# Multi-head attention with residual, then a top-two mixture-of-experts feed-forward layer

A Trainium2 kernel in raw Bass, and a series of changes to it. Each change is traced through the code, then its result is given.

The attention part runs one slot per batch on every engine, in a software pipeline of several batches whose middle slots sit in a `Fori` loop. `pool` normalises a batch and splits it and its context into bf16 pieces in `parts`; `sp` stores these to `pd` in DRAM and reloads them as the stacked rows of `qs` and `ks`. `pe` multiplies those rows for maxima and scores, `act` takes exponentials, and the vector engine takes the maxima, scales the outputs and routes tokens to experts. The expert part then walks tiles of routed rows with split bf16 weights held in `W`. All order between engines and DMAs comes from explicit semaphores, with most targets computed from the batch or tile number.

## The inputs

The reference program's inputs, by name, type and shape:

~~~text
x: float32 [16, 128, 512]
ctx_2048: float32 [16, 128, 512]
itok_B_779_1933: int32 [16]
L0_ffn_gate_w: float32 [8, 512]
L0_ffn_w1: float32 [8, 1024, 512]
L0_ffn_w2: float32 [8, 512, 1024]
L0_ffn_w3: float32 [8, 1024, 512]
~~~

## The kernel

This version passes the check below. Parts that the changes do not touch are left out, as marked.

~~~python
from contextlib import ExitStack
import numpy as np
import concourse.bass as bass
from concourse import mybir
ALU = mybir.AluOpType
ACT = mybir.ActivationFunctionType
F32 = mybir.dt.float32
BF16 = mybir.dt.bfloat16
I32 = mybir.dt.int32
U32 = mybir.dt.uint32
AX_X = mybir.AxisListType.X
P = 128
LOOP_FIRST, LOOP_LAST = 2, 6
LEAD = 5
ENGINE_STEPS = {"prep": 14, "z": 4, "route_a": 6, "route_b": 5}
class Batch:
    def __init__(self, pair, parity, low, high):
        self.pair, self.parity = pair, parity
        self.low, self.high = low, high
    @property
    def n(self):
        return self.pair * 2 + self.parity
    def plus(self, k):
        p = self.parity + k
        return Batch(self.pair + p // 2, p % 2, self.low + k, self.high + k)
    def within(self, first, last):
        inside = first <= self.low and self.high <= last
        assert inside or self.high < first or self.low > last
        return inside
class Steps:
    def __init__(self, wait, sem, index, each):
        self.wait, self.sem, self.index, self.each, self.done = wait, sem, index, each, 0
    def step(self, instruction):
        self.done += 1
        instruction.then_inc(self.sem, 1)
        self.wait(self.sem, self.index * self.each + self.done)
    def end(self):
        assert self.done == self.each, (self.done, self.each)
def build(nc, x, ctx_kv, lengths, wpack, gate_t, out):
    B, HD, L = x.shape
    LK = ctx_kv.shape[2]
    H = 8
    DH = HD // H
    E, _, WLEN = wpack.shape
    D = L
    I = WLEN // (3 * D // P)
    KD, KI = D // P, I // P
    assert WLEN == KD * I * 2 + KI * D and HD == P and L == LK == 512
    SCALE = 1.0 / (64 ** 0.5 * float(np.log(20)))
    EPS = 1e-5
    TOK = B * P
    REG = TOK + P
    T = (2 * TOK + E * (P - 1)) // P
    CH = 1024
    NCH = WLEN // CH
    KROWS, MROW = 6 * DH, 6 * DH
    pd = nc.dram_tensor("parts_dram", [B, 2, P, 6, L], BF16, kind="Internal").ap()
    zs = nc.dram_tensor("slots_dram", [E * REG, D], F32, kind="Internal").ap()
    ys = nc.dram_tensor("expert_out_dram", [T * P, D], F32, kind="Internal").ap()
    sums_dram = nc.dram_tensor("sums_dram", [B, H, L], F32, kind="Internal").ap()
    recips_dram = nc.dram_tensor("recips_dram", [B, H, L], F32, kind="Internal").ap()
    maxima_dram = nc.dram_tensor("maxima_dram", [B, 2, H * L], BF16, kind="Internal").ap()
    with ExitStack() as cx:
        def sb(name, shape, dt):
            return cx.enter_context(nc.sbuf_tensor(name, shape, dt))
        def pb(name, shape, dt=F32):
            return cx.enter_context(nc.psum_tensor(name, shape, dt))
        def sem(name):
            return cx.enter_context(nc.semaphore(name))
        xres = sb("xres", [P, B, L], F32)
        W = sb("W", [P, 2 * 2 * WLEN], BF16)
        stage = sb("stage", [P, 2, CH], F32)
# ... lines 73 to 81 left out
        U = sb("U", [P, 11264], F32)
# ... lines 83 to 139 left out
        xT = U[:, 1024:2048].bitcast(BF16).rearrange("p (b s k t) -> p b s k t", b=2, s=2, k=KD)
        act_g = U[:, 2048:3072]
        hbuf = U[:, 3072:4096]
        hT = U[:, 4096:6144].bitcast(BF16).rearrange("p (b s k t) -> p b s k t", b=2, s=2, k=KI)
        yb = U[:, 6144:7168].rearrange("p (b d) -> p b d", b=2)
        gb = U[:, 7168:11264].rearrange("p (b a d) -> p b a d", b=4, a=2)
        sc = [pb(f"scores{i}", [P, 512]) for i in range(2)]
        p1 = [pb(f"rows{i}", [P, 1024]) for i in range(2)]
        ob = pb("heads_out", [P, 512])
        misc = pb("misc", [P, 512])
        up = [[p1[0][:, 0:512], p1[1][:, 0:512]], [p1[0][:, 512:1024], p1[1][:, 512:1024]]]
        hTp = [sc[0], sc[1]]
        names = """setup numbered consts rows_set gate_in len_in ln_ready sb_ready chain table_chain prep_steps z_steps
            route_a_steps route_b_steps pd_out sums_out rec_out m_out den_in rec_in m_in cv_in p1_ready p1_used scores_ready
            exp_done pv_done og_ready vt_ps vt_ready u_ready us_ready r_ready t_ready x1_ready x1_kept zt_ps zt_ready
            gate_ready gate_used mask_ready rank_ready rank_used idx_ready rec_ready st1_steps
            st2_steps st1_ready st2_ready prep_done z_ready mt_ready m_steps m_ready chunk_steps w_ready
            tab_ready zero_out tiles_done xt_ps xt_hi xt_lo up_ready silu_done h_ready ht_ps ht_hi ht_lo
            yb_ready pool_held dve_held sp_held gexp_ready gate_w_ready comb_steps comb_done out_done attn_done routed cnt_ready zero_ready""".split()
        S = {n: sem(n) for n in names}
        loads = [sem(f"loads{i}") for i in range(2)]
        st_in = [[sem(f"stack{i}{j}") for j in range(2)] for i in range(2)]
        slots_out = [sem(f"slots_out{i}") for i in range(2)]
        w_in = [sem(f"w_in{i}") for i in range(2)]
        xrow_in = [sem(f"xrow_in{i}") for i in range(2)]
        y_out = [sem(f"y_out{i}") for i in range(2)]
        g_in = [sem(f"g_in{i}") for i in range(4)]
        def slots(engine, body):
            for b in range(-3, 2 * LOOP_FIRST):
                body(Batch(b // 2, b % 2, b, b))
            with engine.Fori(LOOP_FIRST, LOOP_LAST) as i:
                for par in range(2):
                    body(Batch(i, par, 2 * LOOP_FIRST + par, 2 * LOOP_LAST - 2 + par))
            for b in range(2 * LOOP_LAST, B + 2):
                body(Batch(b // 2, b % 2, b, b))
        N_CONST = 10
        block = cx.enter_context(nc.Block())
        @block.sync
        def _(sp):
            sp.dma_start(len_i[:, :], lengths.partition_broadcast(P)).then_inc(S["len_in"], 16)
            sp.dma_start(gw[:, :, :], gate_t.rearrange("(k p) e -> p k e", p=P)).then_inc(S["gate_in"], 16)
            sp.wait_ge(S["consts"], N_CONST)
            def reload(b, half_h):
                heads = slice(4 * half_h, 4 * half_h + 4)
                for n, stacked in enumerate((qs, ks)):
                    sp.dma_start(stacked[0:KROWS, b.parity, heads, :],
                                 pd[bass.ds(b.n, 1), n, 4 * DH * half_h:4 * DH * (half_h + 1)].rearrange(
                                     "o (h d) c q -> (o d c) h q", h=4)).then_inc(st_in[b.parity][half_h], 16)
            def store_parts(b, n):
                dst = pd[bass.ds(b.n, 1), n].rearrange("o p c q -> (o p) c q")
                src = parts[:, b.parity]
                for first, count, part in ((0, 3, 0), (3, 2, 1), (5, 1, 2)):
                    values = src[:, 0:count, :] if n == 0 else \
                        src[:, 3 + part:4 + part, :].to_broadcast([P, count, L])
                    sp.dma_start(dst[:, first:first + count, :], values).then_inc(S["pd_out"], 16)
            def slot(b):
                nb = b.plus(1)
                if nb.within(0, B - 1):
                    if b.within(1, B):
                        sp.wait_ge(S["scores_ready"], b.n * 32)
                    reload(nb, 1)
                lb = b.plus(3)
                if lb.within(0, B - 1):
                    if b.within(-1, B):
                        sp.wait_ge(S["prep_done"], b.n + 2)
                    sp.dma_start(xres[:, bass.ds(lb.n, 1), :], x[bass.ds(lb.n, 1)].rearrange("o p q -> p o q")) \
                        .then_inc(loads[lb.parity], 16)
                    sp.dma_start(cin[:, lb.parity, :], ctx_kv[bass.ds(lb.n, 1)].rearrange("o p q -> p (o q)")) \
                        .then_inc(loads[lb.parity], 16)
                pv, pbt = b.plus(-1), b.plus(2)
                behind, ahead2 = pv.within(0, B - 1), pbt.within(0, B - 1)
                if ahead2:
                    sp.wait_ge(S["prep_steps"], (b.n + 2) * ENGINE_STEPS["prep"] + 10)
                    store_parts(pbt, 0)
                if behind:
                    sp.wait_ge(S["og_ready"], b.n * 2)
                    for g in range(2):
                        sp.dma_start(sums_dram[bass.ds(pv.n, 1), 4 * g:4 * g + 4].rearrange("o h q -> (o h) q"),
                                     og[16:113:32, g, :]).then_inc(S["sums_out"], 16)
                    sp.wait_ge(S["sums_out"], b.n * 32)
                    sp.dma_start(den[:, :], sums_dram[bass.ds(pv.n, 1)].rearrange("o h (p f) -> (o h p) f", f=32)) \
                        .then_inc(S["den_in"], 16)
                if ahead2:
                    sp.wait_ge(S["prep_done"], b.n + 3)
                    store_parts(pbt, 1)
                if behind:
                    sp.wait_ge(S["rec_ready"], b.n)
                    sp.dma_start(recips_dram[bass.ds(pv.n, 1)].rearrange("o h (p f) -> (o h p) f", f=32),
                                 rden[:, :]).then_inc(S["rec_out"], 16)
                    sp.wait_ge(S["rec_out"], b.n * 16)
                    sp.nop().then_inc(S["sp_held"], 1)
                    if b.within(2, B):
                        sp.wait_ge(S["r_ready"], b.n - 1)
                    sp.dma_start(r8[:, :], recips_dram[bass.ds(pv.n, 1)].rearrange("o h q -> (o h) q")) \
                        .then_inc(S["rec_in"], 16)
                if ahead2:
                    sp.wait_ge(S["pd_out"], b.n * 96 + 288)
                    sp.nop().then_inc(S["sp_held"], 1)
                    if b.within(0, B - 1):
                        sp.wait_ge(S["scores_ready"], b.n * 32 + 16)
                    reload(pbt, 0)
                if nb.within(0, B - 1):
                    sp.wait_ge(S["m_ready"], b.n + 2)
                    sp.dma_start(maxima_dram[bass.ds(nb.n, 1)].rearrange("o s (c q) -> c (o s) q", q=P),
                                 mrow[:, :, :]).then_inc(S["m_out"], 16)
                    sp.wait_ge(S["m_out"], b.n * 16 + 32)
                    sp.dma_start(qs[MROW:MROW + 2, nb.parity],
                                 maxima_dram[bass.ds(nb.n, 1)].rearrange("o s (h q) -> (o s) h q", h=H)) \
                        .then_inc(S["m_in"], 16)
                if pbt.within(0, B - 1):
                    if nb.within(0, B - 1):
                        sp.wait_ge(S["vt_ps"], b.n + 2)
                    sp.dma_start(cv[:, :], ctx_kv[bass.ds(pbt.n, 1)].rearrange("o p q -> p (o q)")) \
                        .then_inc(S["cv_in"], 16)
# ... lines 254 to 259 left out
            for i in range(2):
                sp.wait_ge(slots_out[i], 32 * (B // 2))
            sp.wait_ge(S["tab_ready"], 1)
            def load_tile(t, par):
                r = sp.value_load(tab[0:1, 0, bass.ds(t, 1)], min_val=0, max_val=E * REG - P)
                sp.dma_start(xrow[:, par, :], zs[bass.ds(r, P), :]).then_inc(xrow_in[par], 16)
            def store_tile(t, par):
                sp.wait_ge(S["yb_ready"], t + 1)
                sp.dma_start(ys[bass.ds(t * P, P), :], yb[:, par, :]).then_inc(y_out[par], 16)
# ... lines 269 to 286 left out
        def _(pool):
            g = nc.gpsimd
            def hold(semaphore, value):
                pool.wait_ge(semaphore, value)
                g.nop().then_inc(S["pool_held"], 1)
            k = S["setup"]
            g.memset(ident[:, :], 0.0).then_inc(k, 1)
            g.memset(selu[:, :, :], 0.0).then_inc(k, 1)
            g.memset(selb[:, :], 0.0).then_inc(k, 1)
            g.memset(ltri[:, :], 1.0).then_inc(k, 1)
            g.memset(vt, 0.0).then_inc(k, 1)
# ... lines 298 to 301 left out
            for gr in range(2):
                v = selu[:, gr, :].rearrange("p (h d) -> p h d", h=H)
                g.affine_select(out=v, in_=v, compare_op=ALU.not_equal, fill=1.0, base=128 * gr,
                                pattern=[[-32, H], [-1, DH]], channel_multiplier=1).then_inc(c, 1)
            v = selb[:, :].rearrange("p (h d) -> p h d", h=H)
            g.affine_select(out=v, in_=v, compare_op=ALU.not_equal, fill=1.0, base=0,
                            pattern=[[-1, H], [0, DH]], channel_multiplier=1).then_inc(c, 1)
            g.affine_select(out=ltri[:, :], in_=ltri[:, :], compare_op=ALU.is_gt, fill=0.0, base=0,
                            pattern=[[1, P]], channel_multiplier=-1).then_inc(c, 1)
            g.memset(onesb[:, :], 1.0).then_inc(c, 1)
            g.memset(vt[:, :, :, :, DH:DH + 1], 1.0).then_inc(c, 1)
            g.memset(nm[:, :, :], 0.0).then_inc(c, 1)
            g.memset(mhalf[:, :], -0.5).then_inc(c, 1)
            g.memset(zero[:, :], 0.0).then_inc(c, 1)
            g.iota(tio_i[:, :], pattern=[[1, T]], base=0, channel_multiplier=0).then_inc(S["numbered"], 1)
            hold(c, N_CONST)
            def high_low(steps, dst_hi, dst_lo, src, tmp=None, moving=False):
                if moving:
                    steps.step(g.tensor_tensor(dst_hi, src, zero[:, :].to_broadcast(src.shape), ALU.add))
                else:
                    steps.step(g.tensor_scalar(dst_hi, src, 1.0, 0.0, ALU.mult, ALU.add))
                steps.step(g.tensor_tensor(tmp if tmp is not None else dst_lo, src, dst_hi, ALU.subtract))
            def split_chunk(dst_half, col, n, n_pair, par, moving=False):
                steps = Steps(hold, S["chunk_steps"], n, 2)
                hold(w_in[par], n_pair * 16 + 16)
                base = dst_half * half
                high_low(steps, W[:, bass.ds(col + base, CH)], W[:, bass.ds(col + (base + WLEN), CH)],
                         stage[:, par, :], moving=moving)
                steps.end()
            def slot(b):
                pbt = b.plus(2)
                if pbt.within(0, B - 1):
                    st = Steps(hold, S["prep_steps"], pbt.n, ENGINE_STEPS["prep"])
                    hold(S["st1_ready"], b.n + 3)
                    if pbt.within(0, 0):
                        hold(S["sb_ready"], 1)
                    if pbt.within(2, B - 1):
                        hold(S["pd_out"], b.n * 96 + 96)
                    mean, var = mv1[:, pbt.parity, 0:1], mv1[:, pbt.parity, 1:2]
                    st.step(g.tensor_scalar(psc[:, 0:1], var, EPS, 1.0, ALU.add, ALU.mult))
                    st.step(g.tensor_tensor(psc[:, 1:2], psc[:, 0:1], mhalf[:, :], ALU.pow))
                    st.step(g.tensor_tensor(psc[:, 2:3], psc[:, 1:2], sb_col[:, bass.ds(pbt.n, 1)], ALU.mult))
                    st.step(g.tensor_scalar(psc[:, 3:4], mean, -1.0, 0.0, ALU.mult, ALU.add))
                    st.step(g.tensor_tensor(norm[:, :], xres[:, bass.ds(pbt.n, 1), :].rearrange("p o q -> p (o q)"),
                                            psc[:, 3:4].to_broadcast([P, L]), ALU.add))
                    st.step(g.tensor_scalar(norm[:, :], norm[:, :], psc[:, 2:3], 0.0, ALU.mult, ALU.add))
                    pt = parts[:, pbt.parity]
                    for c0, src in ((0, norm[:, :]), (3, cin[:, pbt.parity, :])):
                        high_low(st, pt[:, c0, :], None, src, rest[:, :])
                        high_low(st, pt[:, c0 + 1, :], pt[:, c0 + 2, :], rest[:, :])
                    st.end()
                    g.nop().then_inc(S["prep_done"], 1)
                if b.within(1, 1):
                    for n in range(2):
                        pool.dma_start(stage[:, n, :], wpack[0, :, n * CH:(n + 1) * CH]).then_inc(w_in[n], 16)
                if b.within(2, 1 + NCH):
                    n = b.n - 2
                    split_chunk(0, n * CH, n, b.pair - 1, b.parity, moving=True)
                    if b.within(2, NCH - 1):
                        pool.dma_start(stage[:, b.parity, :], wpack[0, :, bass.ds((n + 2) * CH, CH)]) \
                            .then_inc(w_in[b.parity], 16)
                    if b.within(1 + NCH, 1 + NCH):
                        g.nop().then_inc(S["w_ready"], 1)
                pv2 = b.plus(-2)
                if pv2.within(0, B - 1):
                    hold(S["idx_ready"], b.n - 1)
                    for a in range(2):
                        pool.indirect_dma_start(
                            out=zs[:, :], out_offset=bass.IndirectOffsetOnAxis(ap=idx[:, b.parity, a:a + 1], axis=0),
                            in_=z[:, b.parity, :], in_offset=None).then_inc(slots_out[b.parity], 16)
                pv = b.plus(-1)
                if pv.within(0, B - 1):
                    hold(S["t_ready"], b.n)
                    if pv.within(1, B - 1):
                        hold(S["x1_kept"], b.n - 1)
                    xr = xres[:, bass.ds(pv.n, 1), :].rearrange("p o q -> p (o q)")
                    g.tensor_tensor(x1[:, :], xr, tb[:, :], ALU.add).then_inc(S["x1_ready"], 1)
                    hold(S["st2_ready"], b.n)
                    st = Steps(hold, S["z_steps"], pv.n, ENGINE_STEPS["z"])
                    if pv.within(2, B - 1):
                        hold(S["zt_ps"], b.n - 2)
                        hold(slots_out[pv.parity], pv.pair * 32)
                    st.step(g.tensor_scalar(zsc[:, 0:1], mv2[:, 1:2], EPS, 1.0, ALU.add, ALU.mult))
                    st.step(g.tensor_tensor(zsc[:, 1:2], zsc[:, 0:1], mhalf[:, :], ALU.pow))
                    st.step(g.tensor_scalar(zsc[:, 2:3], mv2[:, 0:1], -1.0, 0.0, ALU.mult, ALU.add))
                    st.step(g.tensor_scalar(z[:, pv.parity, :], x1[:, :], zsc[:, 2:3], zsc[:, 1:2], ALU.add, ALU.mult))
                    st.end()
                    g.nop().then_inc(S["z_ready"], 1)
            slots(pool, slot)
            def expert(e, e_par, n0):
                for ch in range(2):
                    pool.dma_start(stage[:, ch, :], wpack[bass.ds(e, 1), :, ch * CH:(ch + 1) * CH].rearrange(
                        "o p c -> p (o c)")).then_inc(w_in[ch], 16)
                for ch in range(NCH):
                    split_chunk(e_par, ch * CH, n0 + ch, (n0 + ch - ch % 2) // 2 if isinstance(n0, int)
                                else e * (NCH // 2) + ch // 2, ch % 2)
                    if ch + 2 < NCH:
                        pool.dma_start(stage[:, ch % 2, :], wpack[bass.ds(e, 1), :, (ch + 2) * CH:(ch + 3) * CH]
                                       .rearrange("o p c -> p (o c)")).then_inc(w_in[ch % 2], 16)
                g.nop().then_inc(S["w_ready"], 1)
# ... lines 402 to 412 left out
            def gather(b, r):
                for a in range(2):
                    pool.indirect_dma_start(
                        out=gb[:, r, a, :], out_offset=None, in_=ys[:, :],
                        in_offset=bass.IndirectOffsetOnAxis(ap=fidx[:, b, a:a + 1], axis=0)) \
                        .then_inc(g_in[r], 16)
# ... lines 419 to 423 left out
        def _(act):
# ... lines 425 to 429 left out
            def slot(b):
                nb, pv, pv2 = b.plus(1), b.plus(-1), b.plus(-2)
                full, behind = b.within(0, B - 1), pv.within(0, B - 1)
                def exps(w, us_):
                    if not full:
                        return
                    for u in us_:
                        j, kk = u // 2, u % 2
                        if u == 0 and (w >= 2 or b.within(1, B - 1)):
                            act.wait_ge(S["pv_done"], b.n * 4 + (w - 1))
                        act.wait_ge(S["scores_ready"], b.n * 32 + (8 * w + u + 1))
                        s.activation(probs[:, w % 2, j, kk, :], sc[u % 2][:, :], ACT.Exp) \
                            .then_inc(S["exp_done"], 1)
                def take_out(bb, gr):
                    act.wait_ge(S["pv_done"], bb.n * 4 + 2 * gr + 2)
                    if bb.within(1, B - 1):
                        act.wait_ge(S["u_ready"], bb.n)
                        act.wait_ge(S["sums_out"], bb.n * 32)
                    s.activation(og[:, gr, :], ob[:, :], ACT.Copy).then_inc(S["og_ready"], 1)
                exps(0, range(0, 1))
                if pv2.within(0, B - 1):
                    act.wait_ge(S["zt_ps"], b.n - 1)
                    if b.within(3, B + 1):
                        act.wait_ge(S["gate_ready"], b.n - 2)
                    s.activation(zt[:, :, :].rearrange("p k t -> p (k t)"), misc[:, :], ACT.Copy) \
                        .then_inc(S["zt_ready"], 1)
                exps(0, range(1, 8))
                if pv.within(0, B - 1):
                    take_out(pv, 1)
                if nb.within(0, B - 1):
                    act.wait_ge(S["vt_ps"], b.n + 2)
                    s.activation(vt[:, nb.parity, :, :, 0:DH], misc[:, :].rearrange("p (k h d) -> p k h d", k=4, h=H),
                                 ACT.Copy).then_inc(S["vt_ready"], 1)
                exps(1, range(0, 4))
                if pv.within(0, B - 1):
                    act.wait_ge(S["u_ready"], b.n)
                    if pv.within(1, B - 1):
                        act.wait_ge(S["t_ready"], b.n - 1)
                    s.activation(us[:, :], misc[:, :], ACT.Copy).then_inc(S["us_ready"], 1)
                exps(1, range(4, 8))
                exps(2, range(8))
                if full:
                    take_out(b, 0)
                exps(3, range(0, 7))
                if behind:
                    act.wait_ge(S["x1_ready"], b.n)
                    s.activation(xres[:, bass.ds(pv.n, 1), :].rearrange("p o q -> p (o q)"), x1[:, :], ACT.Copy) \
                        .then_inc(S["x1_kept"], 1)
                exps(3, range(7, 8))
# ... lines 479 to 481 left out
            def x_high(t, par):
                act.wait_ge(S["xt_ps"], t + 1)
                s.activation(xT[:, par, 0], misc[:, :].rearrange("p (k t) -> p k t", k=KD), ACT.Copy) \
                    .then_inc(S["xt_hi"], 1)
            def tile(t, par, first=False, last=False):
                if not first:
                    act.wait_ge(S["h_ready"], t * 2)
                for n in range(2):
                    act.wait_ge(S["up_ready"], t * 2 + n + 1)
                    s.activation(act_g[:, n * 512:(n + 1) * 512], up[n][0], ACT.Silu).then_inc(S["silu_done"], 1)
                if not last:
                    x_high(t + 1, 1 - par)
                act.wait_ge(S["ht_ps"], t + 1)
                for n in range(2):
                    s.activation(hT[:, par, 0, 4 * n:4 * n + 4, :], hTp[n][:, :].rearrange("p (k t) -> p k t", k=4),
                                 ACT.Copy).then_inc(S["ht_hi"], 1)
# ... lines 498 to 505 left out
        def _(dve):
            v = nc.vector
            v.memset(ks[96:128], 0.0).then_inc(S["rows_set"], 1)
            v.memset(qs[96:128], 0.0).then_inc(S["rows_set"], 1)
            dve.wait_ge(S["rows_set"], 2)
            v.memset(ks[96:98], 1.0).then_inc(S["rows_set"], 1)
            dve.wait_ge(S["ln_ready"], 2)
            v.tensor_scalar(sb_col[:, :], sb_col[:, :], SCALE, None, ALU.mult).then_inc(S["sb_ready"], 1)
# ... lines 514 to 525 left out
            def slot(b):
                nb, pv, pv2, ahead2 = b.plus(1), b.plus(-1), b.plus(-2), b.plus(2)
                def maxima(ks_):
                    for i in ks_:
                        k = (i + LEAD) % 16
                        bb = nb if i + LEAD < 16 else ahead2
                        if not bb.within(0, B - 1):
                            continue
                        if k == 0 and bb.within(2, B - 1):
                            dve.wait_ge(S["mt_ready"], bb.n - 1)
                        dve.wait_ge(S["p1_ready"], bb.n * 16 + (k + 1))
                        v.tensor_reduce(nm[:, bb.parity, 2 * k:2 * k + 2],
                                        p1[k % 2][:, :].rearrange("p (c k) -> p c k", c=2), AX_X, ALU.max,
                                        negate=True).then_inc(S["p1_used"], 1)
                routes = pv2.within(0, B - 1)
                maxima(range(0, 2))
                if routes:
                    a_steps = Steps(dve.wait_ge, S["route_a_steps"], pv2.n, ENGINE_STEPS["route_a"])
                    dve.wait_ge(S["gate_ready"], b.n - 1)
                    two = experts2[:, bass.ds(pv2.n, 1), :].rearrange("p o a -> p (o a)")
                    v.nop().then_inc(S["dve_held"], 1)
                    a_steps.step(v.max(sorted8[:, :], misc[:, 0:E]))
                    v.nop().then_inc(S["dve_held"], 1)
                    a_steps.step(v.max_index(order8[:, :], sorted8[:, :], misc[:, 0:E]))
                    v.nop().then_inc(S["gate_used"], 1)
                maxima(range(2, 3))
                if routes:
# ... lines 553 to 558 left out
                    a_steps.end()
                    v.nop().then_inc(S["mask_ready"], 1)
                maxima(range(3, 7))
                if routes:
                    b_steps = Steps(dve.wait_ge, S["route_b_steps"], pv2.n, ENGINE_STEPS["route_b"])
                    dve.wait_ge(S["rank_ready"], b.n - 1)
                    b_steps.step(v.tensor_tensor(place[:, 2, :], misc[:, 0:E], first_rows[:, :], ALU.add))
                    v.nop().then_inc(S["rank_used"], 1)
                    b_steps.step(v.tensor_tensor(mask_sum[:, :], mask_sum[:, :], maskb[:, :], ALU.add))
                    b_steps.step(v.tensor_tensor(place[:, 0:2, :], masks[:, :, :],
                                                 place[:, 2, :].unsqueeze(1).to_broadcast([P, 2, E]), ALU.mult))
                maxima(range(7, 8))
                if routes:
                    row = rows[:, bass.ds(pv2.n, 1), :].rearrange("p o a -> p (o a)")
                    b_steps.step(v.tensor_reduce(row, place[:, 0:2, :], AX_X, ALU.add))
                    if b.within(4, B + 1):
                        dve.wait_ge(slots_out[pv2.parity], pv2.pair * 32)
                    v.nop().then_inc(S["dve_held"], 1)
                    b_steps.step(v.tensor_copy(idx[:, b.parity, :], row))
                    b_steps.end()
                    v.nop().then_inc(S["idx_ready"], 1)
                maxima(range(8, 9))
                if pv.within(0, B - 1):
                    dve.wait_ge(S["den_in"], b.n * 16)
                    if pv.within(1, B - 1):
                        dve.wait_ge(S["rec_out"], b.n * 16 - 16)
                    v.reciprocal(rden[:, :], den[:, :]).then_inc(S["rec_ready"], 1)
                maxima(range(9, 10))
                lb = b.plus(3)
                if lb.within(0, B - 1):
                    dve.wait_ge(loads[lb.parity], lb.pair * 32 + 32)
                    if lb.within(2, B - 1):
                        dve.wait_ge(S["prep_done"], b.n + 2)
                    if lb.within(1, B - 1):
                        dve.wait_ge(S["st1_ready"], b.n + 3)
                    v.bn_stats(st1[:, :], xres[:, bass.ds(lb.n, 1), :].rearrange("p o q -> p (o q)")) \
                        .then_inc(S["st1_steps"], 1)
                    dve.wait_ge(S["st1_steps"], b.n + 4)
                    v.nop().then_inc(S["dve_held"], 1)
                    v.bn_aggr(mv1[:, lb.parity, :], st1[:, :]).then_inc(S["st1_ready"], 1)
                maxima(range(10, 11))
                if nb.within(0, B - 1):
                    dve.wait_ge(S["mt_ready"], b.n + 2)
                    if nb.within(1, B - 1):
                        dve.wait_ge(S["m_out"], b.n * 16 + 16)
                    v.tensor_copy(mrow[:, 0, :], misc[0:32, 0:P]).then_inc(S["m_steps"], 1)
                    dve.wait_ge(S["m_steps"], b.n + 2)
                    v.tensor_tensor(mrow[:, 1, :], misc[0:32, 0:P], mrow[:, 0, :], ALU.subtract) \
                        .then_inc(S["m_ready"], 1)
                maxima(range(11, 13))
                if pv.within(0, B - 1):
                    dve.wait_ge(S["r_ready"], b.n)
                    dve.wait_ge(S["us_ready"], b.n)
                    if pv.within(1, B - 1):
                        dve.wait_ge(S["x1_ready"], b.n - 1)
                    v.tensor_tensor(tb[:, :], misc[:, :], us[:, :], ALU.mult).then_inc(S["t_ready"], 1)
                maxima(range(13, 14))
                if pv.within(0, B - 1):
# ... lines 617 to 668 left out
            def x_low(t, par):
                dve.wait_ge(S["xt_hi"], t + 1)
                v.tensor_tensor(xT[:, par, 1], misc[:, :].rearrange("p (k t) -> p k t", k=KD), xT[:, par, 0],
                                ALU.subtract).then_inc(S["xt_lo"], 1)
            def take_y(t, par, early=False):
                dve.wait_ge(S["tiles_done"], t + 2)
                if not early:
                    dve.wait_ge(y_out[par], (t - par) * 8)
                v.tensor_copy(yb[:, par, :], ob[:, :]).then_inc(S["yb_ready"], 1)
            def tile(t, par, first=False, last=False, early=False):
                if not first:
                    dve.wait_ge(S["ht_ps"], t)
# ... lines 681 to 714 left out
        def _(pe):
            m = nc.tensor
            pe.wait_ge(S["consts"], N_CONST)
            pe.wait_ge(S["rows_set"], 3)
            pe.wait_ge(S["gate_in"], 16)
            def slot(b):
                nb, pv, pv2 = b.plus(1), b.plus(-1), b.plus(-2)
                full, ahead = b.within(0, B - 1), nb.within(0, B - 1)
                behind = pv.within(0, B - 1)
                def rows_unit(i):
                    k = (i + LEAD) % 16
                    bb = nb if i + LEAD < 16 else b.plus(2)
                    if not bb.within(0, B - 1):
                        return
                    hh, qh = k // 2, k % 2
                    if k % 8 == 0:
                        pe.wait_ge(st_in[bb.parity][k // 8], bb.pair * 32 + 32)
                    if k >= 2 or bb.within(1, B - 1):
                        pe.wait_ge(S["p1_used"], bb.n * 16 + (k - 1))
                    for c in range(2):
                        q0 = (2 * qh + c) * P
                        ins = m.matmul(p1[k % 2][:, c * 512:(c + 1) * 512], qs[0:KROWS, bb.parity, hh, q0:q0 + P],
                                       ks[0:KROWS, bb.parity, hh, :], start=True, stop=True)
                    ins.then_inc(S["p1_ready"], 1)
                def score(w, u):
                    j, kk = u // 2, u % 2
                    h, kc = 4 * (w // 2) + j, 2 * (w % 2) + kk
                    if w == 0 and u == 0:
                        pe.wait_ge(S["m_in"], b.n * 16 + 16)
                    if w or u >= 2 or b.within(1, B - 1):
                        pe.wait_ge(S["exp_done"], b.n * 32 + (8 * w + u - 1))
                    m.matmul(sc[u % 2][:, :], ks[:, b.parity, h, kc * P:(kc + 1) * P], qs[:, b.parity, h, :],
                             start=True, stop=True).then_inc(S["scores_ready"], 1)
                def values(bb, w, kk):
                    if kk == 0:
                        pe.wait_ge(S["exp_done"], bb.n * 32 + 8 * (w + 1))
                        if w == 0:
                            pe.wait_ge(S["vt_ready"], bb.n + 1)
                        if w == 2 or (w == 0 and bb.within(1, B - 1)):
                            pe.wait_ge(S["og_ready"], bb.n * 2 + w // 2)
                    kc = 2 * (w % 2) + kk
                    for j in range(4):
# ... lines 757 to 762 left out
                for w in range(4):
                    for u in range(8):
# ... lines 765 to 768 left out
                        if (w, u) == (0, 3) and pv2.within(0, B - 1):
                            pe.wait_ge(*reader)
                            for k in range(KD):
                                ins = m.matmul(misc[:, 0:E], zt[:, k, :], gw[:, k, :], start=(k == 0),
                                               stop=(k == KD - 1))
                            ins.then_inc(S["gate_ready"], 1)
                            reader = (S["gate_used"], b.n - 1)
                        if u in (3, 6):
# ... lines 777 to 781 left out
                        if (w, u) == (0, 7) and ahead:
                            pe.wait_ge(S["cv_in"], b.n * 16 + 32)
                            if reader:
                                pe.wait_ge(*reader)
                            for kc in range(4):
                                ins = m.transpose(misc[:, kc * P:(kc + 1) * P], cv[:, kc * P:(kc + 1) * P], ident[:, :])
                            ins.then_inc(S["vt_ps"], 1)
                            reader = (S["vt_ready"], b.n + 2)
                        if (w, u) == (1, 2) and behind:
                            if reader:
                                pe.wait_ge(*reader)
                            pe.wait_ge(S["og_ready"], b.n * 2)
                            for gr in range(2):
                                ins = m.matmul(misc[:, :], selu[:, gr, :], og[:, gr, :], start=(gr == 0), stop=(gr == 1))
                            ins.then_inc(S["u_ready"], 1)
                            reader = (S["us_ready"], b.n)
                        if (w, u) == (1, 4) and pv2.within(0, B - 1):
                            pe.wait_ge(*reader)
                            pe.wait_ge(S["mask_ready"], b.n - 1)
                            m.matmul(misc[:, 0:E], ltri[:, :], maskb[:, :], start=True, stop=False)
                            m.matmul(misc[:, 0:E], onesb[:, :], mask_sum[:, :], start=False, stop=True) \
                                .then_inc(S["rank_ready"], 1)
                            reader = (S["rank_used"], b.n - 1)
                        if (w, u) == (2, 6) and ahead:
                            pe.wait_ge(S["p1_used"], b.n * 16 + 32)
                            if reader:
                                pe.wait_ge(*reader)
                            m.transpose(misc[:, 0:P], nm[:, nb.parity, :], ident[:, :]).then_inc(S["mt_ready"], 1)
                            reader = (S["m_ready"], b.n + 2)
                        if (w, u) == (3, 0) and behind:
                            pe.wait_ge(S["rec_in"], b.n * 16)
                            pe.wait_ge(*reader)
                            m.matmul(misc[:, :], selb[:, :], r8[:, :], start=True, stop=True).then_inc(S["r_ready"], 1)
                            reader = (S["t_ready"], b.n)
                        if (w, u) == (3, 6) and behind:
                            pe.wait_ge(S["z_ready"], b.n)
                            pe.wait_ge(*reader)
                            for k in range(KD):
                                ins = m.transpose(misc[:, k * P:(k + 1) * P], z[:, pv.parity, k * P:(k + 1) * P],
                                                  ident[:, :])
                            ins.then_inc(S["zt_ps"], 1)
            slots(pe, slot)
            pe.wait_ge(S["og_ready"], 2 * B)
            m.nop().then_inc(S["attn_done"], 1)
            pe.wait_ge(S["rank_used"], B)
            pe.wait_ge(S["route_b_steps"], ENGINE_STEPS["route_b"] * B)
            m.matmul(misc[:, 0:E], onesb[:, :], mask_sum[:, :], start=True, stop=True).then_inc(S["cnt_ready"], 1)
            pe.wait_ge(S["tab_ready"], 1)
            m.nop().then_inc(S["tiles_done"], 1)
            def x_tile(t, par, first=False):
                pe.wait_ge(xrow_in[par], (t - par) * 8 + 16)
                if not first:
                    pe.wait_ge(S["xt_lo"], t)
                for k in range(KD):
                    ins = m.transpose(misc[:, k * P:(k + 1) * P], xrow[:, par, k * P:(k + 1) * P], ident[:, :])
                ins.then_inc(S["xt_ps"], 1)
            def split_products(bank, stat, w_off, n_chunks, stride, col):
                for k in range(n_chunks):
                    for n, (s_part, w_part) in enumerate(((0, 0), (0, 1), (1, 0))):
                        at_w = w_off + (w_part * WLEN + col + k * stride)
                        ins = m.matmul(bank, stat[:, s_part, k, :], W[:, bass.ds(at_w, 512)],
                                       start=(k == 0 and n == 0), stop=(k == n_chunks - 1 and n == 2))
                return ins
            def half_of(t):
                e = pe.value_load(tab[0:1, 1, bass.ds(t, 1)], min_val=0, max_val=1)
                return e * half
            def up_tile(t, par, first=False):
                ready = pe.value_load(tab[0:1, 2, bass.ds(t, 1)], min_val=1, max_val=E)
                off = half_of(t)
                pe.wait_ge(S["w_ready"], ready)
                pe.wait_ge(S["xt_lo"], t + 1)
                for n in range(2):
                    if not first:
                        pe.wait_ge(S["h_ready"], t * 2 - 1 + n)
                    for wn in range(2):
                        ins = split_products(up[n][wn], xT[:, par], off, KD, I, wn * KD * I + n * 512)
                    ins.then_inc(S["up_ready"], 1)
            def down_tile(t, par, first=False):
                off = half_of(t)
                pe.wait_ge(S["ht_lo"], t * 2 + 2)
                if not first:
                    pe.wait_ge(S["yb_ready"], t)
                ins = split_products(ob[:, :], hT[:, par], off, KI, D, 2 * KD * I)
                ins.then_inc(S["tiles_done"], 1)
            def h_tile(t, par, first=False):
                pe.wait_ge(S["h_ready"], t * 2 + 2)
                if not first:
                    pe.wait_ge(S["ht_lo"], t * 2)
                for k in range(KI):
                    ins = m.transpose(hTp[k // 4][:, (k % 4) * P:(k % 4 + 1) * P], hbuf[:, k * P:(k + 1) * P], ident[:, :])
                ins.then_inc(S["ht_ps"], 1)
            def tile(t, par, last=False, second=False):
                up_tile(t, par)
                if not last:
                    x_tile(t + 1, 1 - par)
                down_tile(t - 1, 1 - par, first=second)
                h_tile(t, par)
# ... lines 879 to 890 left out
def kernel(x, ctx_2048, itok_B_779_1933, L0_ffn_gate_w, L0_ffn_w1, L0_ffn_w2, L0_ffn_w3):
    import concourse.bacc as _bacc
    from concourse.bass_utils import run_bass_kernel_spmd as _run
    def chunked(w):
        w = np.asarray(w)
        e, o, i = w.shape
        return w.transpose(0, 2, 1).reshape(e, i // P, P, o).transpose(0, 2, 1, 3).reshape(e, P, i // P * o)
# ... lines 898 to 906 left out
    args = [nc.dram_tensor(n, a.shape, mybir.dt.from_np(a.dtype), kind="ExternalInput").ap() for n, a in arrays.items()]
    out = nc.dram_tensor("out_dram", arrays["x_dram"].shape, F32, kind="ExternalOutput").ap()
# ... lines 909 to 912 left out
~~~

## The check

Each version is built for the chip and then run in the instruction-level simulator with its race detector on. The run must end, and the outputs must be finite and agree with the reference within bounds. A version can fail by a data race (a PSUM bank conflict among them), a semaphore race, a deadlock, NaN or inf, wrong values, a read of memory that it has not written, or a refusal by the build. The simulator fills memory that was never written with NaN and refuses most reads of bytes that still belong to an earlier tile.

## Change 1, to the kernel above

~~~diff
--- before.py
+++ after.py
@@ -54,7 +54,7 @@
     CH = 1024
     NCH = WLEN // CH
     KROWS, MROW = 6 * DH, 6 * DH
-    pd = nc.dram_tensor("parts_dram", [B, 2, P, 6, L], BF16, kind="Internal").ap()
+    pd = nc.dram_tensor("parts_dram", [B, P, 6, L], BF16, kind="Internal").ap()
     zs = nc.dram_tensor("slots_dram", [E * REG, D], F32, kind="Internal").ap()
     ys = nc.dram_tensor("expert_out_dram", [T * P, D], F32, kind="Internal").ap()
     sums_dram = nc.dram_tensor("sums_dram", [B, H, L], F32, kind="Internal").ap()
@@ -181,17 +181,17 @@
             sp.wait_ge(S["consts"], N_CONST)
             def reload(b, half_h):
                 heads = slice(4 * half_h, 4 * half_h + 4)
-                for n, stacked in enumerate((qs, ks)):
-                    sp.dma_start(stacked[0:KROWS, b.parity, heads, :],
-                                 pd[bass.ds(b.n, 1), n, 4 * DH * half_h:4 * DH * (half_h + 1)].rearrange(
-                                     "o (h d) c q -> (o d c) h q", h=4)).then_inc(st_in[b.parity][half_h], 16)
-            def store_parts(b, n):
-                dst = pd[bass.ds(b.n, 1), n].rearrange("o p c q -> (o p) c q")
-                src = parts[:, b.parity]
-                for first, count, part in ((0, 3, 0), (3, 2, 1), (5, 1, 2)):
-                    values = src[:, 0:count, :] if n == 0 else \
-                        src[:, 3 + part:4 + part, :].to_broadcast([P, count, L])
-                    sp.dma_start(dst[:, first:first + count, :], values).then_inc(S["pd_out"], 16)
+                src = pd[bass.ds(b.n, 1)].rearrange("o p c q -> (o p) c q") \
+                    .rearrange("(h d) c q -> c d h q", h=H)
+                row = 0
+                for n in (3, 2, 1):
+                    for c in range(n):
+                        r = row + DH * c
+                        sp.dma_start(qs[r:r + DH, b.parity, heads, :], src[c, :, heads, :]) \
+                            .then_inc(st_in[b.parity][half_h], 16)
+                        sp.dma_start(ks[r:r + DH, b.parity, heads, :], src[3 + 3 - n, :, heads, :]) \
+                            .then_inc(st_in[b.parity][half_h], 16)
+                    row += DH * n
             def slot(b):
                 nb = b.plus(1)
                 if nb.within(0, B - 1):
@@ -208,9 +208,6 @@
                         .then_inc(loads[lb.parity], 16)
                 pv, pbt = b.plus(-1), b.plus(2)
                 behind, ahead2 = pv.within(0, B - 1), pbt.within(0, B - 1)
-                if ahead2:
-                    sp.wait_ge(S["prep_steps"], (b.n + 2) * ENGINE_STEPS["prep"] + 10)
-                    store_parts(pbt, 0)
                 if behind:
                     sp.wait_ge(S["og_ready"], b.n * 2)
                     for g in range(2):
@@ -221,7 +218,8 @@
                         .then_inc(S["den_in"], 16)
                 if ahead2:
                     sp.wait_ge(S["prep_done"], b.n + 3)
-                    store_parts(pbt, 1)
+                    sp.dma_start(pd[bass.ds(pbt.n, 1)].rearrange("o p c q -> p (o c) q"),
+                                 parts[:, pbt.parity]).then_inc(S["pd_out"], 16)
                 if behind:
                     sp.wait_ge(S["rec_ready"], b.n)
                     sp.dma_start(recips_dram[bass.ds(pv.n, 1)].rearrange("o h (p f) -> (o h p) f", f=32),
@@ -233,7 +231,7 @@
                     sp.dma_start(r8[:, :], recips_dram[bass.ds(pv.n, 1)].rearrange("o h q -> (o h) q")) \
                         .then_inc(S["rec_in"], 16)
                 if ahead2:
-                    sp.wait_ge(S["pd_out"], b.n * 96 + 288)
+                    sp.wait_ge(S["pd_out"], b.n * 16 + 48)
                     sp.nop().then_inc(S["sp_held"], 1)
                     if b.within(0, B - 1):
                         sp.wait_ge(S["scores_ready"], b.n * 32 + 16)
@@ -336,7 +334,7 @@
                     if pbt.within(0, 0):
                         hold(S["sb_ready"], 1)
                     if pbt.within(2, B - 1):
-                        hold(S["pd_out"], b.n * 96 + 96)
+                        hold(S["pd_out"], b.n * 16 + 16)
                     mean, var = mv1[:, pbt.parity, 0:1], mv1[:, pbt.parity, 1:2]
                     st.step(g.tensor_scalar(psc[:, 0:1], var, EPS, 1.0, ALU.add, ALU.mult))
                     st.step(g.tensor_tensor(psc[:, 1:2], psc[:, 0:1], mhalf[:, :], ALU.pow))
@@ -728,7 +726,7 @@
                         return
                     hh, qh = k // 2, k % 2
                     if k % 8 == 0:
-                        pe.wait_ge(st_in[bb.parity][k // 8], bb.pair * 32 + 32)
+                        pe.wait_ge(st_in[bb.parity][k // 8], bb.pair * 192 + 192)
                     if k >= 2 or bb.within(1, B - 1):
                         pe.wait_ge(S["p1_used"], bb.n * 16 + (k - 1))
                     for c in range(2):
~~~

The change stores the six parts of each batch to `pd` once, in one DMA, and has `reload` build the stacked rows of `qs` and `ks` with twelve DMAs, with the counts on `pd_out` and `st_in` rewritten. Two things are to be checked: whether every row of `qs` meets the same channel and the intended part in `ks`, and whether each new `st_in` and `pd_out` target equals the full count of its transfers.

`high_low` leaves the three pieces of `norm` in parts 0 to 2 and those of `cin` in parts 3 to 5. In `reload`, `n` = 3, 2, 1 starts at rows 0, 48 and 80. Each 16-row block of `qs` takes `src[c, :, heads, :]` and the same rows of `ks` take `src[3 + 3 - n, :, heads, :]`, which pairs parts (0,3), (1,3), (2,3), (0,4), (1,4), (0,5). Both sides run over `d` with the same `heads`, so channels agree, and 6 × 16 fills `KROWS` = 96.

One call issues 12 DMAs of 16, or 192, and the wait is `bb.pair * 192 + 192`. The next call on that semaphore first waits for `scores_ready` of the batch two earlier, whose scores `pe` issues after its own `st_in` wait, so counts never mix.

`pd_out` gains 16 per batch. `b.n * 16 + 48` is batches 0 to b+2 in full, and `sp` issues no later store before it. The `pool` hold, `b.n * 16 + 16`, is batches 0 to b, the last to use that half of `parts`.

Verdict: it passes the check.

Result: the version passed the check.

## Change 2, on top of change 1

~~~diff
--- before.py
+++ after.py
@@ -726,7 +726,7 @@
                         return
                     hh, qh = k // 2, k % 2
                     if k % 8 == 0:
-                        pe.wait_ge(st_in[bb.parity][k // 8], bb.pair * 192 + 192)
+                        pe.wait_ge(st_in[bb.parity][k // 8], bb.pair * 32 + 32)
                     if k >= 2 or bb.within(1, B - 1):
                         pe.wait_ge(S["p1_used"], bb.n * 16 + (k - 1))
                     for c in range(2):
@@ -800,17 +800,18 @@
                             m.matmul(misc[:, 0:E], onesb[:, :], mask_sum[:, :], start=False, stop=True) \
                                 .then_inc(S["rank_ready"], 1)
                             reader = (S["rank_used"], b.n - 1)
-                        if (w, u) == (2, 6) and ahead:
+                        if (w, u) == (2, 7) and behind:
+                            pe.wait_ge(S["rec_in"], b.n * 16)
+                            if reader:
+                                pe.wait_ge(*reader)
+                            m.matmul(misc[:, :], selb[:, :], r8[:, :], start=True, stop=True).then_inc(S["r_ready"], 1)
+                            reader = (S["t_ready"], b.n)
+                        if (w, u) == (3, 0) and ahead:
                             pe.wait_ge(S["p1_used"], b.n * 16 + 32)
                             if reader:
                                 pe.wait_ge(*reader)
                             m.transpose(misc[:, 0:P], nm[:, nb.parity, :], ident[:, :]).then_inc(S["mt_ready"], 1)
                             reader = (S["m_ready"], b.n + 2)
-                        if (w, u) == (3, 0) and behind:
-                            pe.wait_ge(S["rec_in"], b.n * 16)
-                            pe.wait_ge(*reader)
-                            m.matmul(misc[:, :], selb[:, :], r8[:, :], start=True, stop=True).then_inc(S["r_ready"], 1)
-                            reader = (S["t_ready"], b.n)
                         if (w, u) == (3, 6) and behind:
                             pe.wait_ge(S["z_ready"], b.n)
                             pe.wait_ge(*reader)
~~~

The change sets the `st_in` wait in `rows_unit` to 32 per pair and issues the `selb` matmul at `(2, 7)`, ahead of the `nm` transpose, now at `(3, 0)`. Two things are to be checked: whether the `st_in` target covers every `reload` transfer into the rows `rows_unit` reads, and whether the vector engine can signal `t_ready` without needing the `mt_ready` that `pe` now signals later.

In the version it starts from, one `reload` issues twelve DMAs, each with `.then_inc(st_in[b.parity][half_h], 16)`, so one batch and half adds 192. `rows_unit` then reads `qs[0:KROWS, ...]` and `ks[0:KROWS, ...]`, all 96 rows. For batch 0 the wait is now `st_in[0][0]` ≥ 32, which any two of the twelve transfers, or fractions of several, can supply. The Trainium skill's DMA page says an intermediate count does not tell which bytes have landed. The matmul can therefore read rows still in flight. For pair 1 the target of 64 lies below the 192 of pair 0 and orders none of pair 1's own transfers.

The vector engine waits for `mt_ready` ≥ `b.n + 2` before it reaches `t_ready`. In slot 1, `pe` at `(3, 0)` waits for `t_ready` ≥ 1 before the transpose that raises `mt_ready` from 2 to 3, while the vector engine needs that 3 before its multiply raises `t_ready` to 1. This circle is a second fault.

The `st_in` wait of batch 0 belongs to `i` = 11 of slot -2, three slots earlier, so the semaphore race is met first.

Verdict: it fails with a semaphore race.

Result: the version failed with a semaphore race.

~~~text
SemaphoreRace: PE (I-5495) waits for semaphore $183 stack00 >= 32, which can be met by SP (I-63) (incremented it to 16), SP (I-64) (incremented it to 32) and also by SP (I-67) (incremented it to 80), SP (I-68) (incremented it to 96): on hardware the wait may pass after either.
~~~

## Change 3, to the kernel above

~~~diff
--- before.py
+++ after.py
@@ -233,7 +233,7 @@
                     sp.dma_start(r8[:, :], recips_dram[bass.ds(pv.n, 1)].rearrange("o h q -> (o h) q")) \
                         .then_inc(S["rec_in"], 16)
                 if ahead2:
-                    sp.wait_ge(S["pd_out"], b.n * 96 + 288)
+                    sp.wait_ge(S["pd_out"], b.n * 16 + 48)
                     sp.nop().then_inc(S["sp_held"], 1)
                     if b.within(0, B - 1):
                         sp.wait_ge(S["scores_ready"], b.n * 32 + 16)
~~~

The change sets the `pd_out` value that `sp` awaits before `reload(pbt, 0)` to `b.n * 16 + 48`. Two things are to be checked: whether that wait guarantees that all `store_parts` transfers of batch `pbt` have landed in `pd` before `reload(pbt, 0)` reads it, and whether the next slot's `reload(nb, 1)` reads `pd` only after those same transfers have landed.

`store_parts` issues three DMAs per call and is called for `n` = 0 and `n` = 1, so each batch adds 6 × 16 = 96 to `pd_out`. In slot -2, where `pbt` is batch 0, all six are issued and `sp` then waits for -2 × 16 + 48 = 16. One finished transfer supplies that, and so do early engine increments of several; the Trainium skill's DMA page warns of just this when transfers in flight share a semaphore. `reload(pbt, 0)` reads both `n` and all six `c` of `pd` for the batch, so none of its six sources need have landed in full. The wait can pass after different stores: a semaphore race, and stale rows on a chip. For batch 1 the target is 32, below even the 96 of batch 0.

In slot -1, `reload(nb, 1)` reads the other half of batch 0's channels. `b.within(1, B)` is false there, so no wait precedes it, and between the two reloads `sp` has no further wait on `pd_out`. The second read is equally unordered against the six stores.

Verdict: it fails with a semaphore race.

Result: the version failed with a semaphore race.

~~~text
SemaphoreRace: SP (I-68) waits for semaphore $114 pd_out >= 16, which can be met by SP (I-60) (incremented it to 16) and also by SP (I-66) (incremented it to 96): on hardware the wait may pass after either.
~~~

## Change 4, to the kernel above

~~~diff
--- before.py
+++ after.py
@@ -336,7 +336,7 @@
                     if pbt.within(0, 0):
                         hold(S["sb_ready"], 1)
                     if pbt.within(2, B - 1):
-                        hold(S["pd_out"], b.n * 96 + 96)
+                        hold(S["pd_out"], b.n * 16 + 16)
                     mean, var = mv1[:, pbt.parity, 0:1], mv1[:, pbt.parity, 1:2]
                     st.step(g.tensor_scalar(psc[:, 0:1], var, EPS, 1.0, ALU.add, ALU.mult))
                     st.step(g.tensor_tensor(psc[:, 1:2], psc[:, 0:1], mhalf[:, :], ALU.pow))
~~~

The change sets the `pd_out` value that `pool` holds on before preparing batch `pbt` to `b.n * 16 + 16`. Two things are to be checked: whether `pool` overwrites `parts[:, pbt.parity]` only after all `store_parts` transfers of the batch two earlier have read it, and whether the hold on `st1_ready`, through `loads`, places `pool` after the `pd_out` wait of `sp` for that earlier batch.

Six `store_parts` transfers of 16 make 96 per batch on `pd_out`, so the full count through batch b is `b.n * 96 + 96`. In slot b `pool` prepares batch b+2, which reuses the half of `parts` that the stores of batch b read. Its hold now asks for 16(b+1), a sixth of that count, and by itself would not show those reads finished.

An earlier hold in the same slot, `hold(S["st1_ready"], b.n + 3)`, needs the `bn_aggr` of batch b+2. The vector engine issues that after waiting on `loads[lb.parity]` for `lb.pair * 32 + 32`, both loads of batch b+2. `sp` issues these loads in slot b-1. Its program has then passed slot b-2, where it waited for (b-2) × 96 + 288 = 96b + 96, every store of batches 0 to b. For b = 0 this is the wait for 96 in slot -2, followed by the load of batch 2 in slot -1.

So when `pool` reaches the `pd_out` hold, the value already exceeds its target through increments ordered before it. No increment still in flight decides the wait, and the overwrite of `parts` follows the last read.

Verdict: it passes the check.

Result: the version passed the check.
